# A change to a kernel

A Trainium2 kernel in raw Bass. Each change is traced through the code before it is run; then its result is given, and at the end why.

## The inputs

From the reference program:

~~~python
kernel_name = 'mk_gnn_resnorm_d4_gnn_r32_c984d5'
~~~

The reference program's inputs, by name, type and shape:

~~~text
x: float32 [3125, 32]
src: int32 [100000]
dst: int32 [100000]
edge_type_86: int32 [100000]
L0_gnn_weight: float32 [16, 32, 32]
L0_gnn_w_comp: float32 [86, 16]
L0_gnn_self_loop_weight: float32 [32, 32]
L0_gnn_A1_w: float32 [32, 32]
L0_gnn_A1_b: float32 [32]
L0_gnn_A2_w: float32 [32, 32]
L0_gnn_A2_b: float32 [32]
L0_gnn_rel_emb: float32 [86, 32]
L2_gnn_attn_w: float32 [64]
~~~

## The kernel

This version passes the check below. Parts that the changes do not touch are left out, as marked.

~~~python
from contextlib import ExitStack
from math import sqrt
import concourse.bass as bass
from concourse import mybir
F32, I32 = mybir.dt.float32, mybir.dt.int32
BF16, F16, FP8, U8 = mybir.dt.bfloat16, mybir.dt.float16, mybir.dt.float8e4, mybir.dt.uint8
ALU, ACT, AX = mybir.AluOpType, mybir.ActivationFunctionType, mybir.AxisListType
P = 128
NODES, FEAT = 3125, 32
BLOCKS = -(-NODES // P)
NODES_PAD = BLOCKS * P
EDGES = 100000
TILES = -(-EDGES // P)
RELS, BASES = 86, 16
ROW = 64
BANK = 512
CHUNKS = [(c, min(BANK, NODES - c)) for c in range(0, NODES, BANK)]
PER_BANK = BANK // ROW
STEPS, ALPHA = 10, 0.1
# ... lines 20 to 23 left out
GROUP = 16
GROUPS = -(-NODES // GROUP)
SLOTS = 5
WINDOW = SLOTS * P
PART = 7
UNROLL = 2 * PART
TURNS = GROUPS // UNROLL
# ... lines 31 to 36 stand in the diff
PER_ROW = EDGES // ROWS_CHECKED
RUNS = PER_ROW // RUN
EDGES_PAD = -(-(EDGES + WINDOW) // P) * P
NOWHERE = NODES_PAD - 1
assert NOWHERE >= (GROUPS + AHEAD) * GROUP
ROWS_BY_SCALAR = 3
PAIRS = BLOCKS * GROUP
assert TURNS * UNROLL == GROUPS and PAIRS <= BANK and WINDOW % RUN == 0
MIXES = BASES + 1
REL_COLS = FEAT + BASES
MIXES_AT_ONCE = 4
MIX_STEPS = -(-MIXES // MIXES_AT_ONCE)
# ... lines 49 to 54 stand in the diff
def rows_of(b):
    return min(P, NODES - b * P)
class Chain:
    def __init__(self, eng, sem):
        self.eng, self.sem, self.count, self.loops = eng, sem, 0, []
    def value(self):
        total = self.count
        for var, per_turn, _, _ in self.loops:
            total = var * per_turn + total
        return total
    def link(self, instruction):
        self.step(instruction)
        self.wait()
    def step(self, instruction):
# ... lines 69 to 72 left out
    def enter(self, var, turns, per_turn):
        self.loops.append((var, per_turn, turns, self.count))
    def leave(self):
        _, per_turn, turns, start = self.loops.pop()
        assert self.count - start == per_turn, (self.count - start, per_turn)
        self.count = start + turns * per_turn
class Carver:
    def __init__(self, whole, words):
        self.whole, self.words, self.at = whole, words, 0
    def cut(self, cols, dt=F32, n=P, n0=0):
        size = {F32: 4, I32: 4, BF16: 2, F16: 2, FP8: 1}[dt]
        words = -(-cols * size // 4)
        ap = self.whole[n0:n0 + n, self.at:self.at + words]
        self.at += words
        assert self.at <= self.words, (self.at, self.words)
        return (ap if dt == F32 else ap.bitcast(dt))[:, 0:cols]
def gnn(nc, x_pad, edges, weight, w_comp, w_comp_t, self_loop, a1_t, a2_t, rel_emb, attn_w, out):
    ctx = ExitStack()
    with ctx:
        def sb(name, shape, dt=F32):
            return ctx.enter_context(nc.sbuf_tensor(name, shape, dt))
        def sem(name):
            return ctx.enter_context(nc.semaphore(name))
        feat_table = nc.dram_tensor("feat_table", [NODES_PAD, ROW], F32, kind="Internal").ap()
        dst_table = nc.dram_tensor("dst_table", [NODES_PAD, FEAT], F32, kind="Internal").ap()
# ... lines 98 to 104 stand in the diff
        work = sb("work", [P, BLOCKS, FEAT])
        stat = sb("stat", [P, 4, BLOCKS])
        src_norm = sb("src_norm", [P, BLOCKS])
        dst_norm = sb("dst_norm", [P, BLOCKS])
        aggT_parts = sb("aggT", [FEAT + 1, SPAN + COLS])
        aggT = aggT_parts[:, SPAN:SPAN + COLS]
        a12 = sb("a12", [FEAT + 1, 2 * FEAT])
        wc = sb("wc", [BASES, RELS])
        wb = sb("wb", [BASES, FEAT * FEAT])
        sl = sb("sl", [FEAT, FEAT])
        attn = sb("attn", [P, 2 * FEAT])
        mix = sb("mix", [P, MIXES, FEAT])
        rel_side = sb("rel_side", [DST_AT, REL_COLS])
        ident = sb("ident", [P, P])
        ident_bf = sb("ident_bf", [P, P], BF16)
        ones = sb("ones", [P, P])
        eps = sb("eps", [P, 1])
        pair_no = sb("pair_no", [P, PAIRS], F16)
        row_no = sb("row_no", [P, P], BF16)
        dst_no = sb("dst_no", [P, GROUP], BF16)
        first_dst = sb("first_dst", [P, WINDOWS])
# ... lines 126 to 135 stand in the diff
        last_row = old.cut(BLOCKS * ROW).rearrange("p (b c) -> p b c", b=BLOCKS)
        lastT = old.cut(NODES_PAD, n=FEAT)
        last_edge = old.cut(BLOCKS * EDGE_COLS, I32).rearrange("p (b c) -> p b c", b=BLOCKS)
        rel_rows = old.cut(REL_ROW, n=RELS)
        last_no, last_src = old.cut(BLOCKS, I32), old.cut(BLOCKS, I32)
# ... lines 141 to 146 stand in the diff
        xT = prep.cut(NODES_PAD, n=FEAT + 1)
        checked = prep.cut(PER_ROW * EDGE_COLS, I32, n=ROWS_CHECKED).rearrange("p (e c) -> p e c", c=EDGE_COLS)
        unsorted = prep.cut(PER_ROW, n=ROWS_CHECKED)
# ... lines 150 to 162 left out
        dst_off, pair_of, row_f, rel_f, score, weight_e = [per_slot() for _ in range(6)]
        coeff = sweep.cut(UNROLL * SLOTS * MIXES).rearrange("p (u k m) -> p u k m", u=UNROLL, k=SLOTS)
        xp = sweep.cut(PART * SLOTS * ROW).rearrange("p (u k c) -> p u k c", u=PART, k=SLOTS)
# ... lines 166 to 174 left out
        turn_fp8 = sweep.cut(2 * BLOCKS * SPAN, FP8)
        turn_adj = turn_fp8.rearrange("p (h b n) -> p h b n", h=2, b=BLOCKS)
        turn_bytes = turn_fp8.bitcast(U8).rearrange("p (h b n) -> p h b n", h=2, b=BLOCKS)
# ... lines 178 to 187 stand in the diff
        spread_of = dense.cut(4)
        keep_at = dense.at
        row1, row2 = dense.cut(NODES), dense.cut(NODES)
        shared_at = dense.at
        diag1, diag2 = dense.cut(NODES_PAD), dense.cut(NODES_PAD)
        dense.at = keep_at
        top = dense.cut(NODES)
        dense.at = shared_at
        PIECES = [(0, 2 * BANK), (2 * BANK, 2 * BANK), (4 * BANK, NODES - 4 * BANK)]
        EXP_BUFFERS = 4
        exps = dense.cut(EXP_BUFFERS * 2 * PIECES[-1][1]).rearrange("p (s e c) -> p s e c", s=EXP_BUFFERS, e=2)
# ... lines 199 to 201 left out
        ps = ctx.enter_context(nc.psum_tensor("ps", [P, 8 * BANK], F32))
        def ps_block(b, cols, n=P, first_bank=0):
            at = first_bank * BANK + b * ROW
            return ps[0:n, at:at + cols]
        def ps_blocks(cols, b0, b1, n=P):
            return ps[0:n, b0 * ROW:b1 * ROW].rearrange("p (b c) -> p b c", c=ROW)[:, :, 0:cols]
        RUNS_AT = 7 * BANK
        inputs_loaded = sem("inputs_loaded")
        constants_made = sem("constants_made")
        cleared = sem("cleared")
        side_loaded = sem("side_loaded")
        vector_steps = sem("vector_steps")
        xT_out, xT_ready = sem("xT_out"), sem("xT_ready")
# ... lines 215 to 232 left out
        sync_turns, tensor_turns = sem("sync_turns"), sem("tensor_turns")
        sweep_steps, scalar_turns = sem("sweep_steps"), sem("scalar_turns")
        flags_counted, flags_summed = sem("flags_counted"), sem("flags_summed")
# ... lines 236 to 243 stand in the diff
        level_ready, diag1_ready, diag2_ready = sem("level_ready"), sem("diag1_ready"), sem("diag2_ready")
        row1_out, row2_out = sem("row1_out"), sem("row2_out")
        row1_copied, row2_copied = sem("row1_copied"), sem("row2_copied")
# ... lines 247 to 270 left out
        summed = [p for p in range(6) if p != P_MAX]
        nth_sum = {p: n + 1 for n, p in enumerate(summed)}
# ... lines 273 to 284 left out
        def _(sp):
# ... lines 286 to 359 left out
        def _(pool):
# ... lines 361 to 426 left out
        def _(pe):
            pe.wait_ge(inputs_loaded, 16 * LOADS)
            pe.wait_ge(constants_made, CONSTANTS)
            for b in range(BLOCKS):
                mm = nc.tensor.matmul(ps[0:FEAT, b * P:(b + 1) * P], x[:, b, :], ident[:], start=True, stop=True)
                if b % 4 == 3 or b == BLOCKS - 1:
                    mm.then_inc(xT_out, 1)
            pe.wait_ge(cleared, 2)
            for b in range(BLOCKS):
                if b % 4 == 0:
                    pe.wait_ge(xT_ready, b // 4 + 1)
                mm = nc.tensor.matmul(ps_block(b, 2 * FEAT), xT[:, b * P:(b + 1) * P], a12[:], start=True, stop=True)
                if b % PER_BANK == PER_BANK - 1 or b == BLOCKS - 1:
                    mm.then_inc(projected, 1)
# ... lines 441 to 443 left out
            def run_sweep():
                for s, n in ((pairs_used, 2), (mixed_used, UNROLL), (per_edge_out, UNROLL), (moved_out, 1)):
                    pe.sem_inc(s, n)
                def transpose_side(i, u):
                    pe.wait_ge(side_hot_ready, i * UNROLL + (u + 1))
                    pe.wait_ge(side_hotT_copied, i * UNROLL + (u + 1))
                    for k in range(SLOTS):
                        mm = nc.tensor.matmul(ps[0:SIDE, TURNED + k * P:TURNED + (k + 1) * P],
                                              side_hot[:, u % UNROLL, k, :], ident_bf[:], start=True, stop=True)
                    mm.then_inc(side_hotT_out, 1)
                def fetch_per_edge(i, u):
# ... lines 455 to 459 left out
                    for k in range(SLOTS):
                        for j in range(3):
                            mm = nc.tensor.matmul(ps[:, FETCHED + k * REL_COLS:FETCHED + (k + 1) * REL_COLS],
                                                  side_hotT[:, u % 2, k * P:(k + 1) * P], side[:, s, j, :],
                                                  start=(j == 0), stop=(j == 2))
                    mm.then_inc(per_edge_out, 1)
                def count_pairs(i, u):
# ... lines 467 to 470 left out
                    for k in range(SLOTS):
                        mm = nc.tensor.matmul(ps[:, at:at + PAIRS], row_hot[:, u % 2, k, :], pair_hot[:, u % 2, k, :],
                                              start=(k == 0), stop=(k == SLOTS - 1))
                    mm.then_inc(pairs_used, 1)
                def sum_mixed(i, u):
# ... lines 476 to 478 left out
                    for k in range(SLOTS):
                        q = k % 4
                        mm = nc.tensor.matmul(ps[q * FEAT:(q + 1) * FEAT, at:at + GROUP * MIXES],
                                              xp[:, u % PART, k, 0:FEAT], mixed[:, u % 2, k].rearrange("p d m -> p (d m)"),
                                              start=(k < 4), stop=(k + 4 >= SLOTS), tile_position=(0, q * FEAT))
                    mm.then_inc(mixed_used, 1)
                def times_bases(i, h, mixes):
# ... lines 486 to 488 left out
                    for m in mixes:
                        mm = nc.tensor.matmul(ps[0:FEAT, MOVED:MOVED + SPAN], mix[:, m, :], sumsT[:, at:at + SPAN, m],
                                              start=(m == 0), stop=(m == MIXES - 1))
                    if m == MIXES - 1:
                        mm.then_inc(moved_out, 1)
# ... lines 494 to 498 left out
                with pe.Fori(0, TURNS) as i:
                    for u in range(UNROLL):
                        fetch_per_edge(i, u + 1)
                        transpose_side(i, u + 2)
                        if 1 <= u % PART <= MIX_STEPS:
                            first = (u % PART - 1) * MIXES_AT_ONCE
                            times_bases(i, u // PART - 1, range(first, min(first + MIXES_AT_ONCE, MIXES)))
# ... lines 506 to 511 left out
            def run_dense():
                def to_nodes(cols, nth):
                    for b in range(BLOCKS):
                        if b % 4 == 0:
                            pe.wait_ge(layer_copied, (nth - 1) * len(CHUNKS) + b // 4 + 1)
# ... lines 517 to 555 stand in the diff
                    mm = nc.tensor.matmul(ps[0:n, b * P:(b + 1) * P], top[:, b * P:b * P + n], ident[:],
                                          start=True, stop=True)
                    if b % 4 == 3 or b == BLOCKS - 1:
                        mm.then_inc(d_top_out, 1)
                for at, w in CHUNKS:
# ... lines 561 to 563 left out
                for c, (at, w) in enumerate(CHUNKS):
# ... lines 565 to 568 left out
                pe.wait_ge(row2_copied, len(CHUNKS))
                for nth, buf, b, at, w in exp_pieces():
                    pe.wait_ge(soft_ready, nth + 1)
                    for c in range(0, w, BANK):
                        cw = min(BANK, w - c)
                        mm = nc.tensor.matmul(ps[0:FEAT + 1, at + c:at + c + cw], agg[:, b, :],
                                              exps[:, buf, 1, c:c + cw], start=(b == 0), stop=(b == BLOCKS - 1))
# ... lines 576 to 583 stand in the diff
                                          start=True, stop=True)
                mm.then_inc(relations_out, 1)
                pe.sem_inc(tile_done, 1)
                def edge_sums(p, tile):
                    cols = SUM_COLS[p]
                    for c, w in CHUNKS:
                        nc.tensor.matmul(ps[0:cols, c:c + w], zeros[:, 0:cols], zeros[:, 0:w], start=True, stop=False)
                    with pe.Fori(0, TILES) as t:
                        pe.wait_ge(tile_ready, t + tile + 1)
                        for c, w in CHUNKS:
                            mm = nc.tensor.matmul(ps[0:cols, c:c + w], val[:, 0:cols], hot[:, c:c + w],
                                                  start=False, stop=False)
                        mm.then_inc(tile_done, 1)
                    for c, w in CHUNKS:
                        mm = nc.tensor.matmul(ps[0:cols, c:c + w], zeros[:, 0:cols], zeros[:, 0:w], start=False, stop=True)
                    mm.then_inc(sums_out, 1)
                def to_nodes(p, nth):
                    pe.wait_ge(sums_copied, nth)
                    cols = SUM_COLS[p]
                    for b in range(BLOCKS):
                        mm = nc.tensor.matmul(ps_block(b, cols, rows_of(b)), aggT[0:cols, b * P:b * P + rows_of(b)],
                                              ident[0:cols, 0:cols], start=True, stop=True)
                    mm.then_inc(nodes_out, 1)
                def top_to_nodes(nth):
                    pe.wait_ge(top_ready, nth)
                    for b in range(BLOCKS):
                        n = rows_of(b)
                        mm = nc.tensor.matmul(ps[0:n, b * P:(b + 1) * P], top_g[:, b * P:b * P + n], ident[:],
                                              start=True, stop=True)
                    mm.then_inc(top_out, 1)
                for p in range(P_PROP):
# ... lines 615 to 618 left out
                    if p == P_REL:
# ... lines 620 to 622 left out
                        for b in range(BLOCKS):
                            mm = nc.tensor.matmul(ps[0:FEAT, b * P:(b + 1) * P], last_row[:, b, 0:FEAT], ident[:],
                                                  start=True, stop=True)
                        mm.then_inc(lastT_out, 1)
                        pe.wait_ge(lastT_ready, 1)
                        for b in range(BLOCKS):
                            mm = nc.tensor.matmul(ps_block(b, FEAT), lastT[:, b * P:(b + 1) * P], sl[:],
                                                  start=True, stop=True)
                        mm.then_inc(current_out, 1)
# ... lines 632 to 639 left out
        def _(act):
# ... lines 641 to 643 left out
            for nth, c in enumerate(range(0, NODES_PAD, BANK)):
                w = min(BANK, NODES_PAD - c)
                act.wait_ge(xT_out, nth + 1)
                a.copy(xT[0:FEAT, c:c + w], ps[0:FEAT, c:c + w]).then_inc(xT_ready, 1)
# ... lines 648 to 654 left out
            def run_sweep():
# ... lines 656 to 658 left out
                def make_rows(i, u):
# ... lines 660 to 663 left out
                    for k in range(ROWS_BY_SCALAR):
                        last = a.activation(row_hot[:, h, k, :], row_no[:], ACT.Square, bias=row_f[:, s, k:k + 1],
                                            scale=-1.0)
                    last.then_inc(row_distances, 1)
# ... lines 668 to 670 left out
                def copy_side(i, u):
                    act.wait_ge(side_hotT_out, i * UNROLL + (u + 1))
                    act.wait_ge(per_edge_out, i * UNROLL + (u + UNROLL - 1))
                    a.copy(side_hotT[:, u % 2, :], ps[0:SIDE, TURNED:TURNED + WINDOW]).then_inc(side_hotT_copied, 1)
# ... lines 675 to 700 left out
                def move_adj(i, h):
                    act.wait_ge(adj_copied, i * UNROLL + (h * PART + PART + 2))
                    act.sem_inc(scalar_turns, 1)
                    a.activation(adj_bytes[:, :, bass.ds(i * (2 * SPAN) + h * SPAN, SPAN)], turn_bytes[:, h],
                                 ACT.Copy).then_inc(adj_moved, 1)
                def move_sums(i, h):
                    act.wait_ge(moved_out, i * 2 + (h + 3))
                    act.sem_inc(scalar_turns, 1)
                    a.copy(aggT_parts[0:FEAT, bass.ds(i * (2 * SPAN) + (h + 1) * SPAN, SPAN)],
# ... lines 710 to 717 left out
                with act.Fori(0, TURNS) as i:
# ... lines 719 to 731 left out
                move_sums(TURNS, -1)
            def run_dense():
                def root(nth):
# ... lines 735 to 749 stand in the diff
                     .then_inc(degree_out, 1)
                    act.wait_ge(degree_out, b + 1)
                act.wait_ge(level_ready, 1)
                for b in range(BLOCKS):
                    a.activation(diag1[:, b * P:(b + 1) * P], ident[:], ACT.Copy, scale=level[:, b:b + 1])\
                     .then_inc(diag1_ready, 1)
                for c, (at, w) in enumerate(CHUNKS):
                    act.wait_ge(row1_out, c + 1)
                    a.copy(row1[:, at:at + w], ps[:, at:at + w]).then_inc(row1_copied, 1)
                act.wait_ge(row2_copied, len(CHUNKS))
# ... lines 760 to 763 left out
                    a.activation(exps[:, buf, 1, 0:w], row2[:, at:at + w], ACT.Exp, bias=s_src_small[:, b:b + 1])\
                     .then_inc(exps_ready, 1)
                root(3)
# ... lines 767 to 775 stand in the diff
                    act.wait_ge(score_out, t + 1)
                    nc.scalar.activation(score_g[:, 1:2], score_g[:, 0:1], ACT.Tanh, scale=1.0 / sqrt(FEAT))\
                       .then_inc(weight_out, 1)
                for n in (1, 2):
                    act.wait_ge(root_in, n)
                    nc.scalar.activation(stat[:, 2, :], stat[:, 1, :], ACT.Sqrt, bias=eps[:], scale=1.0 / FEAT)\
                       .then_inc(root_out, 1)
                with act.Fori(0, TILES) as t:
# ... lines 784 to 786 left out
                nc.scalar.activation(stat[:, 2, :], stat[:, 1, :], ACT.Sqrt, bias=eps[:], scale=1.0 / FEAT)\
                   .then_inc(root_out, 1)
                act.wait_ge(root_in, 4)
                nc.scalar.activation(src_norm[:], src_norm[:], ACT.Sqrt).then_inc(root_out, 1)
                nc.scalar.activation(dst_norm[:], dst_norm[:], ACT.Sqrt).then_inc(root_out, 1)
                act.wait_ge(root_in, 5)
                nc.scalar.activation(stat[:, 2, :], stat[:, 1, :], ACT.Sqrt, bias=eps[:], scale=1.0 / FEAT)\
# ... lines 794 to 796 left out
        def _(dve):
            v = nc.vector
            chain = Chain(dve, vector_steps)
            link = chain.link
            def spread(per_node, cols):
                return per_node.unsqueeze(2).to_broadcast([P, BLOCKS, cols])
            def norm_start(link):
                link(v.tensor_reduce(stat[:, 0, :], x[:], AX.X, ALU.add))
                link(v.tensor_scalar(stat[:, 0, :], stat[:, 0, :], -1.0 / FEAT, None, ALU.mult))
# ... lines 806 to 811 left out
            def split(link, whole, rest, to):
                link(v.tensor_copy(to[0], whole))
                link(v.tensor_tensor(rest, whole, to[0], ALU.subtract))
                link(v.tensor_copy(to[1], rest))
                link(v.tensor_tensor(to[2], rest, to[1], ALU.subtract))
# ... lines 817 to 828 left out
            link(v.tensor_tensor(below, run_last.unsqueeze(1).to_broadcast(n),
                                 first_dst[0:ROWS_CHECKED, :].unsqueeze(2).to_broadcast(n), ALU.is_lt))
            link(v.tensor_reduce(runs_below[:, 0:WINDOWS], below, AX.X, ALU.add))
            dve.sem_inc(runs_counted, 1)
            dve.wait_ge(dst_rows_made, 1)
            rest = split_rest.rearrange("p (b f) -> p b f", b=BLOCKS)
            split(link, dst_rows[:], rest, [q_parts[:, :, j, :] for j in range(3)])
            dve.sem_inc(parts_split, 1)
            dve.wait_ge(side_loaded, 32)
            split(link, rel_side[:], split_rest[0:DST_AT, 0:REL_COLS], [rel_parts[:, j, :] for j in range(3)])
# ... lines 839 to 841 left out
            link(v.tensor_tensor(flag_parts[0:1, 1:2], found[:, 1:2], found[:, 0:1], ALU.subtract))
            span = unsorted[0:1, 0:GROUPS]
            link(v.tensor_tensor(span, found[:, 1:GROUPS + 1], found[:, 0:GROUPS], ALU.subtract))
            link(v.tensor_reduce(flag_parts[0:1, 1:2], span, AX.X, ALU.max))
# ... lines 846 to 853 left out
            def run_sweep():
                chain = Chain(dve, sweep_steps)
                link, step = chain.link, chain.step
                link(v.memset(side, 0.0))
# ... lines 858 to 863 stand in the diff
                def decode(i, h):
                    own = slice(h * PART, (h + 1) * PART)
                    for u in range(h * PART, (h + 1) * PART):
# ... lines 867 to 869 left out
                    step(v.tensor_scalar(block_of, src, 7, None, ALU.logical_shift_right))
                    step(v.tensor_scalar(row_of, src, P - 1, None, ALU.bitwise_and))
                    step(v.tensor_copy(rel_f[:, own, :], rel))
                    step(v.tensor_tensor(coeff[:, own, :, BASES], dst, after, ALU.not_equal))
                    step(v.tensor_tensor(off, dst, first_dst[:, bass.ds(i * UNROLL + h * PART, PART)].unsqueeze(2)
                                         .to_broadcast([P, PART, SLOTS]), ALU.subtract))
                    chain.wait()
                    step(v.tensor_copy(row_f[:, own, :], row_of))
                    step(v.tensor_scalar(hot, off, 0.0, None, ALU.is_ge))
                    chain.wait()
                    step(v.scalar_tensor_tensor(out=hot, in0=off, scalar=float(GROUP), in1=hot,
                                                op0=ALU.is_lt, op1=ALU.mult))
                    step(v.scalar_tensor_tensor(out=pair, in0=block_of, scalar=float(GROUP), in1=off,
                                                op0=ALU.mult, op1=ALU.add))
                    chain.wait()
                    step(v.scalar_tensor_tensor(out=pair, in0=pair, scalar=1.0, in1=hot, op0=ALU.add, op1=ALU.mult))
                    step(v.scalar_tensor_tensor(out=off, in0=off, scalar=1.0, in1=hot, op0=ALU.add, op1=ALU.mult))
                    chain.wait()
                    n = [P, PART * SLOTS, GROUP]
                    link(v.tensor_tensor(side_hot[:, own, :, DST_AT:SIDE].rearrange("p u k d -> p (u k) d"),
                                         dst_no[:].unsqueeze(1).to_broadcast(n),
                                         off.rearrange("p u k -> p (u k)").unsqueeze(2).to_broadcast(n), ALU.is_equal))
# ... lines 892 to 898 left out
                def make_pairs(i, u):
                    s, h = u % UNROLL, u % 2
                    dve.wait_ge(pairs_used, i * UNROLL + (u + 1))
                    for k in range(SLOTS):
                        if k >= ROWS_BY_SCALAR:
                            v.tensor_scalar(row_hot[:, h, k, :], row_no[:], row_f[:, s, k:k + 1], None, ALU.is_equal)
                        last = v.tensor_scalar(pair_hot[:, h, k, :], pair_no[:], pair_of[:, s, k:k + 1], None,
                                               ALU.is_equal)
                    last.then_inc(pairs_ready, 1)
                def score_edges(i, u):
# ... lines 909 to 911 left out
                    v.tensor_reduce(score[:, u, :], product, AX.X, ALU.add).then_inc(score_ready, 1)
                def make_mixed(i, u):
# ... lines 914 to 920 left out
                    v.tensor_tensor(mixed[:, u % 2], side_hot[:, u, :, DST_AT:SIDE].unsqueeze(3).to_broadcast(n),
                                    coeff[:, u].unsqueeze(2).to_broadcast(n), ALU.mult).then_inc(mixed_ready, 1)
# ... lines 923 to 927 left out
                with dve.Fori(0, TURNS) as i:
# ... lines 929 to 942 left out
                    chain.leave()
                dve.wait_ge(moved_copied, 2 * TURNS + 2)
                link(v.tensor_reduce(flag_parts[:, 1:2], square_sums, AX.X, ALU.max))
# ... lines 946 to 950 left out
            def run_dense():
                chain = Chain(dve, dense_steps)
                link = chain.link
# ... lines 954 to 958 left out
                def to_agg(cols, nth):
                    dve.wait_ge(layer_nodes, nth)
                    for b in range(0, BLOCKS - 1, PER_BANK):
                        link(v.tensor_copy(agg[:, b:b + PER_BANK, 0:cols], ps_blocks(cols, b, b + PER_BANK)))
                    n = rows_of(BLOCKS - 1)
                    link(v.tensor_copy(agg[0:n, BLOCKS - 1:BLOCKS, 0:cols], ps_blocks(cols, BLOCKS - 1, BLOCKS, n)))
# ... lines 965 to 998 stand in the diff
                    link(v.tensor_tensor(work[:], x[:], w, ALU.mult))
                    link(v.tensor_reduce(to, work[:], AX.X, ALU.add))
                own_scores(0, s_src)
                link(v.tensor_reduce(spread_of[:, 0:1], s_src, AX.X, ALU.max, apply_absolute_value=True))
# ... lines 1003 to 1005 left out
                link(v.reciprocal(spread_of[:, 3:4], spread_of[:, 2:3]))
                link(v.tensor_scalar(s_max, s_src, spread_of[:, 3:4], 0.75, ALU.mult, ALU.add))
                link(v.tensor_scalar(top, adj[:, 0, 0:NODES], s_max[:, 0:1], None, ALU.min))
                for b in range(1, BLOCKS):
                    link(v.scalar_tensor_tensor(out=top, in0=adj[:, b, 0:NODES], scalar=s_max[:, b:b + 1], in1=top,
# ... lines 1011 to 1014 left out
                link(v.tensor_copy(agg[:, :, 0:FEAT], x[:]))
                link(v.memset(agg[:, :, FEAT:FEAT + 1], 1.0))
                for c in range(len(CHUNKS)):
                    b0, b1, n = chunk_blocks(c)
                    dve.wait_ge(d_top_out, c + 1)
                    link(v.tensor_reduce(s_max[0:n, b0:b1], ps[0:n, b0 * P:b1 * P].rearrange("p (b c) -> p b c", c=P),
                                         AX.X, ALU.max))
                link(v.tensor_scalar(s_max, s_max, -0.75, spread_of[:, 2:3], ALU.add, ALU.mult))
                link(v.tensor_tensor(s_max, s_max, s_dst, ALU.add))
                link(v.scalar_tensor_tensor(out=s_max, in0=s_max, scalar=SLOPE, in1=s_max, op0=ALU.mult, op1=ALU.max))
                link(v.tensor_tensor(level, s_dst, s_max, ALU.subtract))
                dve.sem_inc(level_ready, 1)
                link(v.scalar_tensor_tensor(out=s_dst, in0=s_dst, scalar=SLOPE, in1=s_max, op0=ALU.mult,
                                            op1=ALU.subtract))
                for b in range(BLOCKS):
                    v.tensor_scalar(diag2[:, b * P:(b + 1) * P], ident[:], s_dst[:, b:b + 1], None, ALU.mult)\
                     .then_inc(diag2_ready, 1)
                for c, (at, w) in enumerate(CHUNKS):
                    dve.wait_ge(row2_out, c + 1)
                    v.tensor_copy(row2[:, at:at + w], ps[:, at:at + w]).then_inc(row2_copied, 1)
                def mask(nth, buf, b, at, w):
                    dve.wait_ge(larger_ready, nth + 1)
                    v.scalar_tensor_tensor(out=exps[:, buf, 1, 0:w], in0=exps[:, buf, 0, 0:w], scalar=1.0,
                                           in1=adj[:, b, at:at + w], op0=ALU.min, op1=ALU.mult)\
                     .then_inc(soft_ready, 1)
                before = None
                for piece in exp_pieces():
# ... lines 1042 to 1045 left out
                    if before:
                        mask(*before)
                    before = piece
                mask(*before)
                dve.wait_ge(soft_used, len(PIECES) * BLOCKS)
                for at, w in CHUNKS:
                    v.tensor_copy(aggT[:, at:at + w], ps[0:FEAT + 1, at:at + w]).then_inc(layer_copied, 1)
                to_agg(FEAT + 1, 2)
                link(v.tensor_scalar(stat[:, 0, :], agg[:, :, FEAT], 1e-30, None, ALU.max))
                link(v.reciprocal(stat[:, 1, :], stat[:, 0, :]))
                link(v.tensor_tensor(work[:], agg[:, :, 0:FEAT], spread(stat[:, 1, :], FEAT), ALU.mult))
                link(v.tensor_tensor(x[:], x[:], work[:], ALU.add))
                layer_norm(3)
                dve.wait_ge(degree_out, BLOCKS)
# ... lines 1060 to 1092 stand in the diff
            def run_general():
                chain = Chain(dve, general_steps)
                link = chain.link
                def layer_norm(_, roots):
# ... lines 1097 to 1100 left out
                def sums_to_nodes(p, nth):
                    cols = SUM_COLS[p]
                    dve.wait_ge(sums_out, nth)
                    for c, w in CHUNKS:
                        link(v.tensor_copy(aggT[0:cols, c:c + w], ps[0:cols, c:c + w]))
                    dve.sem_inc(sums_copied, 1)
                    dve.wait_ge(nodes_out, nth)
                    for b in range(0, BLOCKS, PER_BANK):
                        e = min(b + PER_BANK, BLOCKS - 1)
                        if e > b:
                            link(v.tensor_copy(agg[:, b:e, 0:cols], ps_blocks(cols, b, e)))
                    n = rows_of(BLOCKS - 1)
                    link(v.tensor_copy(agg[0:n, BLOCKS - 1:BLOCKS, 0:cols], ps_blocks(cols, BLOCKS - 1, BLOCKS, n)))
                def top_to_nodes(nth):
                    dve.sem_inc(top_ready, 1)
                    dve.wait_ge(top_out, nth)
                    for b in range(BLOCKS):
                        n = rows_of(b)
                        link(v.tensor_reduce(stat[0:n, 3, b:b + 1], ps[0:n, b * P:(b + 1) * P], AX.X, ALU.max))
# ... lines 1120 to 1216 left out
                with dve.Fori(0, TILES) as t:
# ... lines 1218 to 1220 left out
                    link(v.tensor_tensor(score_g[:, 0:1], score_g[:, 3:4], dst_row[:, 1:2], ALU.subtract))
# ... lines 1222 to 1227 left out
                    chain.leave()
                sums_to_nodes(P_SOFT, nth_sum[P_SOFT])
                link(v.tensor_scalar(stat[:, 0, :], agg[:, :, FEAT:FEAT + 1].rearrange("p b c -> p (b c)"), 1e-30, None,
                                     ALU.max))
                link(v.reciprocal(stat[:, 1, :], stat[:, 0, :]))
                link(v.tensor_tensor(work[:], agg[:, :, 0:FEAT], spread(stat[:, 1, :], FEAT), ALU.mult))
                link(v.tensor_tensor(x[:], x[:], work[:], ALU.add))
# ... lines 1235 to 1237 left out
                with dve.Fori(0, TILES) as t:
                    chain.enter(t, TILES, 2)
# ... lines 1240 to 1243 left out
                    chain.leave()
                sums_to_nodes(P_OUTDEG, nth_sum[P_OUTDEG])
                link(v.tensor_scalar(src_norm[:], agg[:, :, 0:1].rearrange("p b c -> p (b c)"), 1.0, None, ALU.max))
                dve.sem_inc(root_in, 1)
                dve.wait_ge(root_out, 5)
                link(v.reciprocal(stat[:, 0, :], src_norm[:]))
# ... lines 1250 to 1256 stand in the diff
                PER_STEP = 3 * TILES + len(CHUNKS) + 4 + 3
                with dve.Fori(0, STEPS) as s:
                    chain.enter(s, STEPS, PER_STEP)
                    dve.wait_ge(rows_in_cleared, s + 1)
                    dve.sem_inc(vector_turns, 1)
# ... lines 1262 to 1268 stand in the diff
                link(v.tensor_tensor(x[:], x[:], work[:], ALU.add))
                layer_norm(5, 6)
                dve.sem_inc(result_ready, 1)
# ... lines 1272 to 1278 left out
def kernel(**inputs):
# ... lines 1280 to 1287 left out
    for c, name in enumerate(("src", "dst", "edge_type_86")):
# ... lines 1289 to 1311 left out
~~~

## The check

Each version is built for the chip and then run in the instruction-level simulator with its race detector on. The run must end, and the outputs must be finite and agree with the reference within bounds. A version can fail by a data race, a semaphore race, a deadlock, NaN or inf, wrong values, a read of memory that it has not written, or a refusal by the build. The simulator fills memory that was never written with NaN and refuses most reads of bytes that still belong to an earlier tile. The race detector takes semaphore waits and drains, with what follows from them, as order. Queue order serves between TensorE's matmuls and transposes, except in the row-tile case below; on another engine it does not order a compute instruction's write after an earlier compute instruction's read, whatever the distance. It also counts as data races, when nothing orders them, two engines on one PSUM bank and 32-partition quadrant, reads included; two matmuls from different row tiles of one tiling mode into one bank and quadrant; and two Pool instructions in which different Q7 cores both read or both write the same 16 partitions, the cores being counted from each operand's start partition. A wait on an engine's compute instruction covers its earlier compute instructions. Most reads of SBUF or PSUM bytes last written under another tensor's name are refused, padding included.

## Change 1, to the kernel above

~~~diff
--- before.py
+++ after.py
@@ -31,6 +31,7 @@
 AHEAD = 2
 SPAN = PART * GROUP
 COLS = GROUPS * GROUP
+ADJ_COLS = BLOCKS * P
 WINDOWS = GROUPS + PART
 RUN = 20
 ROWS_CHECKED = 125
@@ -49,6 +50,12 @@
 DST_AT = 96
 SIDE = DST_AT + GROUP
 ADJ_MAX = 16
+PARTS = 2 * FEAT + 1
+PART_SCALE = 128.0
+SET = 4
+SETS = -(-BLOCKS // SET)
+SUM_AT = 72
+EARLY = 5 * SET
 P_REL, P_SUM, P_MAX, P_SOFT, P_OUTDEG, P_PROP = range(6)
 ROWS_GATHERED = {P_REL: 3, P_SUM: 1, P_MAX: 2, P_SOFT: 2, P_OUTDEG: 0, P_PROP: 1}
 SUM_COLS = {P_REL: FEAT, P_SUM: FEAT + 1, P_SOFT: FEAT + 1, P_OUTDEG: 1, P_PROP: FEAT}
@@ -98,7 +105,6 @@
         dst_parts = nc.dram_tensor("dst_parts", [NODES_PAD + P, 3 * FEAT], BF16, kind="Internal").ap()
         rel_table = nc.dram_tensor("rel_table", [RELS, REL_ROW], F32, kind="Internal").ap()
         x = sb("x", [P, BLOCKS, FEAT])
-        x0 = sb("x0", [P, BLOCKS, FEAT])
         rows = sb("rows", [P, BLOCKS, ROW])
         dst_rows = sb("dst_rows", [P, BLOCKS, FEAT])
         agg = sb("agg", [P, BLOCKS, FEAT + 1])
@@ -126,10 +132,10 @@
         flags = sb("flags", [1, 2], I32)
         window_at = sb("window_at", [1, WINDOWS], I32)
         flag_parts = sb("flag_parts", [P, 4])
-        ADJ_WORDS = -(-BLOCKS * COLS // 4)
+        ADJ_WORDS = -(-BLOCKS * ADJ_COLS // 4)
         adj_words = sb("adj_words", [P, ADJ_WORDS])
-        adj = adj_words[:, :].bitcast(FP8)[:, 0:BLOCKS * COLS].rearrange("p (b n) -> p b n", b=BLOCKS)
-        adj_bytes = adj_words[:, :].bitcast(U8)[:, 0:BLOCKS * COLS].rearrange("p (b n) -> p b n", b=BLOCKS)
+        adj = adj_words[:, :].bitcast(FP8)[:, 0:BLOCKS * ADJ_COLS].rearrange("p (b n) -> p b n", b=BLOCKS)
+        adj_bytes = adj_words[:, :].bitcast(U8)[:, 0:BLOCKS * ADJ_COLS].rearrange("p (b n) -> p b n", b=BLOCKS)
         old = Carver(adj_words, ADJ_WORDS)
         node_no, hot, top_g = old.cut(NODES), old.cut(NODES), old.cut(NODES)
         rel_row, prod_g = old.cut(REL_ROW), old.cut(FEAT * FEAT).rearrange("p (o i) -> p o i", o=FEAT)
@@ -141,6 +147,7 @@
         zeros = old.cut(BANK)
         edge, src_row, dst_row = old.cut(EDGE_COLS, I32), old.cut(ROW), old.cut(FEAT)
         score_g, edge_no, val = old.cut(4), old.cut(1), old.cut(FEAT + 1)
+        start_g = old.cut(BLOCKS * FEAT).rearrange("p (b f) -> p b f", b=BLOCKS)
         ARENA = 21650
         arena = sb("arena", [P, ARENA])
         prep = Carver(arena, ARENA)
@@ -178,10 +185,9 @@
         square_sums = sweep.cut(GROUPS + 1)
         COUNTS, TURNED, FETCHED, MIXED, MOVED = [bank * BANK for bank in (0, 2, 4, 5, 7)]
         dense = Carver(arena, ARENA)
-        parts = dense.cut(2 * BLOCKS * P, BF16).rearrange("p (s b c) -> p s b c", s=2, b=BLOCKS)
-        fold = dense.cut(FEAT + 1, n=3 * FEAT + 1)
-        chunkT = dense.cut(2 * BANK, n=3 * FEAT + 1).rearrange("p (s c) -> p s c", s=2)
-        fresh = dense.cut(2 * 4 * FEAT).rearrange("p (s b f) -> p s b f", s=2, b=4)
+        parts = dense.cut(2 * BLOCKS * (PARTS + 1), F16).rearrange("p (s b c) -> p s b c", s=2, b=BLOCKS)
+        restart = dense.cut(BLOCKS * FEAT).rearrange("p (b f) -> p b f", b=BLOCKS)
+        keep, unscale = dense.cut(BLOCKS), dense.cut(BLOCKS)
         counted = dense.cut(NODES, BF16)
         src_count = dense.cut(BLOCKS)
         s_src, s_src_small, s_dst, s_max, level = [dense.cut(BLOCKS) for _ in range(5)]
@@ -236,8 +242,7 @@
         dense_steps = sem("dense_steps")
         layer_sums, layer_nodes, layer_copied = sem("layer_sums"), sem("layer_nodes"), sem("layer_copied")
         d_root_in, d_root_out = sem("d_root_in"), sem("d_root_out")
-        parts_ready, chunk_out, chunk_copied = sem("parts_ready"), sem("chunk_out"), sem("chunk_copied")
-        fold_out, fold_taken = sem("fold_out"), sem("fold_taken")
+        parts_ready, set_summed = sem("parts_ready"), sem("set_summed")
         degree_out = sem("degree_out")
         range_in, range_out = sem("range_in"), sem("range_out")
         d_top_ready, d_top_out = sem("d_top_ready"), sem("d_top_out")
@@ -517,39 +522,23 @@
                         mm = nc.tensor.matmul(ps_block(b, cols, rows_of(b)), aggT[0:cols, b * P:b * P + rows_of(b)],
                                               ident[0:cols, 0:cols], start=True, stop=True)
                     mm.then_inc(layer_nodes, 1)
-                def fold_chunk(c, before, parity):
-                    pe.wait_ge(chunk_copied, before + (c + 1))
-                    pe.wait_ge(fold_taken, before + (c + 1))
-                    at = CHUNKS[c][0]
-                    for b in range(at // P, min(at // P + 4, BLOCKS)):
-                        n = rows_of(b)
-                        col = (4 + parity) * BANK + (b * P - at) // P * ROW
-                        mm = nc.tensor.matmul(ps[0:n, col:col + FEAT + 1],
-                                              chunkT[:, parity, b * P - at:b * P - at + n], fold,
-                                              start=True, stop=True)
-                    mm.then_inc(fold_out, 1)
-                def neighbour_sum(before, half):
-                    early = 5 * 4
-                    order = [(0, 0, early), (1, 0, early), (0, early, BLOCKS), (1, early, BLOCKS)]
-                    order += [(c, 0, BLOCKS) for c in range(2, len(CHUNKS))]
-                    for step, (c, b0, b1) in enumerate(order):
-                        at, w = CHUNKS[c]
-                        for b in range(b0, b1):
-                            if c == 0 and b % 4 == 0:
-                                pe.wait_ge(parts_ready, before + (b // 4 + 1))
-                                pe.sem_inc(tensor_turns, 1)
-                            bank = c % 4 * BANK
-                            mm = nc.tensor.matmul(ps[:, bank:bank + w], parts[:, half, b, :], adj[:, b, at:at + w],
-                                                  start=(b == 0), stop=(b == BLOCKS - 1))
-                        if b1 == BLOCKS:
-                            mm.then_inc(chunk_out, 1)
-                            if c:
-                                fold_chunk(c - 1, before, (c - 1 + half * len(CHUNKS)) % 2)
-                    c = len(CHUNKS) - 1
-                    fold_chunk(c, before, (c + half * len(CHUNKS)) % 2)
-                pe.sem_inc(fold_taken, 2)
+                def neighbour_sum(before, half, cols):
+                    for n in range(SETS):
+                        blocks = range(n * SET, min((n + 1) * SET, BLOCKS))
+                        spans = [(0, EARLY), (EARLY, BLOCKS)] if n == 0 else [(0, BLOCKS)]
+                        for first, last in spans:
+                            for j in blocks:
+                                at = (half * SET + j % SET) * BANK + n * SUM_AT
+                                for b in range(first, last):
+                                    if n == 0 and j == 0 and b % SET == 0:
+                                        pe.wait_ge(parts_ready, before + (b // SET + 1))
+                                        pe.sem_inc(tensor_turns, 1)
+                                    mm = nc.tensor.matmul(ps[:, at:at + cols], adj[:, b, j * P:(j + 1) * P],
+                                                          parts[:, half, b, 0:cols],
+                                                          start=(b == 0), stop=(b == BLOCKS - 1))
+                        mm.then_inc(set_summed, 1)
                 to_nodes(FEAT, 1)
-                neighbour_sum(0, 1)
+                neighbour_sum(0, 1, PARTS)
                 pe.wait_ge(d_top_ready, 1)
                 for b in range(BLOCKS):
                     n = rows_of(b)
@@ -576,8 +565,8 @@
                     mm.then_inc(soft_used, 1)
                 to_nodes(FEAT + 1, 2)
                 with pe.Fori(0, STEPS // 2) as s:
-                    neighbour_sum(s * (2 * len(CHUNKS)) + len(CHUNKS), 0)
-                    neighbour_sum(s * (2 * len(CHUNKS)) + 2 * len(CHUNKS), 1)
+                    neighbour_sum(s * (2 * SETS) + SETS, 0, 2 * FEAT)
+                    neighbour_sum(s * (2 * SETS) + 2 * SETS, 1, 2 * FEAT)
             def run_general():
                 for c in range(FEAT * FEAT // BANK):
                     mm = nc.tensor.matmul(ps[0:RELS, c * BANK:(c + 1) * BANK], wc[:], wb[:, c * BANK:(c + 1) * BANK],
@@ -735,15 +724,7 @@
                     act.wait_ge(d_root_in, nth)
                     a.activation(stat[:, 2, :], stat[:, 1, :], ACT.Sqrt, bias=eps[:], scale=1.0 / FEAT)\
                      .then_inc(d_root_out, 1)
-                def copy_chunks(before, first=False, half=0):
-                    for c, (at, w) in enumerate(CHUNKS):
-                        act.wait_ge(chunk_out, before + (c + 1))
-                        if not (first and c < 2):
-                            act.wait_ge(fold_out, before + (c - 1))
-                        a.copy(chunkT[:, (c + half * len(CHUNKS)) % 2, 0:w],
-                               ps[0:3 * FEAT + 1, c % 4 * BANK:c % 4 * BANK + w]).then_inc(chunk_copied, 1)
                 root(1)
-                copy_chunks(0, True, 1)
                 root(2)
                 for b in range(BLOCKS):
                     a.activation(counted, adj[:, b, 0:NODES], ACT.Copy, accum_out=src_count[:, b:b + 1])\
@@ -767,9 +748,6 @@
                 act.wait_ge(d_root_in, 4)
                 a.activation(src_norm[:], src_norm[:], ACT.Sqrt)
                 a.activation(dst_norm[:], dst_norm[:], ACT.Sqrt).then_inc(d_root_out, 1)
-                with act.Fori(0, STEPS // 2) as s:
-                    copy_chunks(s * (2 * len(CHUNKS)) + len(CHUNKS), half=0)
-                    copy_chunks(s * (2 * len(CHUNKS)) + 2 * len(CHUNKS), half=1)
                 root(5)
             def run_general():
                 with act.Fori(0, TILES) as t:
@@ -858,6 +836,7 @@
                 link(v.tensor_copy(side[0:DST_AT], rel_parts.unsqueeze(1).to_broadcast([DST_AT, UNROLL, 3, REL_COLS])))
                 dve.sem_inc(cleared, 1)
                 link(v.memset(square_sums, 0.0))
+                link(v.memset(adj_bytes[:, :, COLS:ADJ_COLS], 0))
                 link(v.memset(sumsT[:, SPAN:2 * SPAN, :], 0.0))
                 dve.sem_inc(score_ready, UNROLL)
                 dve.sem_inc(mixed_ready, 1)
@@ -965,34 +944,34 @@
                 def chunk_blocks(c):
                     b0 = CHUNKS[c][0] // P
                     return b0, min(b0 + 4, BLOCKS), P if c + 1 < len(CHUNKS) else rows_of(BLOCKS - 1)
-                def folded(c, parity, cols):
-                    b0, b1, n = chunk_blocks(c)
-                    at = (4 + parity) * BANK
-                    return ps[0:n, at:at + (b1 - b0) * ROW].rearrange("p (b c) -> p b c", c=ROW)[:, :, 0:cols]
-                def split_nodes(half, b0, b1, n, whole, rest):
-                    split(link, whole, rest, [parts[0:n, half, b0:b1, j * FEAT:(j + 1) * FEAT] for j in range(3)])
-                    dve.sem_inc(parts_ready, 1)
+                def set_blocks(n):
+                    return n * SET, min((n + 1) * SET, BLOCKS)
+                def summed(n, half, cols):
+                    b0, b1 = set_blocks(n)
+                    banks = ps[:, half * SET * BANK:(half + 1) * SET * BANK].rearrange("p (k c) -> p k c", c=BANK)
+                    return banks[:, 0:b1 - b0, n * SUM_AT + cols.start:n * SUM_AT + cols.stop]
+                def both_parts(n, half):
+                    return summed(n, half, slice(0, 2 * FEAT)).rearrange("p k (h f) -> p k f h", h=2)
+                HIGH, LOW, COUNT = slice(0, FEAT), slice(FEAT, 2 * FEAT), slice(2 * FEAT, PARTS)
                 dve.sem_inc(layer_copied, len(CHUNKS))
-                link(v.memset(parts, 0.0))
-                link(v.memset(parts[:, :, :, 3 * FEAT:3 * FEAT + 1], 1.0))
-                link(v.memset(fold, 0.0))
-                for q in range(0, 3 * FEAT, FEAT):
-                    link(v.tensor_copy(fold[q:q + FEAT, 0:FEAT], ident[q:q + FEAT, q:q + FEAT]))
-                link(v.memset(fold[3 * FEAT:3 * FEAT + 1, FEAT:FEAT + 1], 1.0))
+                link(v.memset(parts[:, 1, :, COUNT], 1.0))
                 to_agg(FEAT, 1)
                 link(v.tensor_scalar(work[:], agg[:, :, 0:FEAT], 0.0, None, ALU.max))
                 link(v.tensor_tensor(x[:], x[:], work[:], ALU.add))
                 layer_norm(1)
-                for c in range(len(CHUNKS)):
-                    b0, b1, _ = chunk_blocks(c)
-                    split_nodes(1, b0, b1, P, x[:, b0:b1, :], work[:, b0:b1, :])
-                for c in range(len(CHUNKS)):
-                    b0, b1, n = chunk_blocks(c)
-                    dve.wait_ge(fold_out, c + 1)
-                    link(v.tensor_copy(agg[0:n, b0:b1, :], folded(c, (c + len(CHUNKS)) % 2, FEAT + 1)))
-                    dve.sem_inc(fold_taken, 1)
-                link(v.tensor_scalar(dst_norm[:], agg[:, :, FEAT], 1.0, None, ALU.max))
-                link(v.tensor_tensor(x[:], x[:], agg[:, :, 0:FEAT], ALU.add))
+                for n in range(SETS):
+                    b0, b1 = set_blocks(n)
+                    link(v.tensor_scalar(parts[:, 1, b0:b1, HIGH], x[:, b0:b1, :], PART_SCALE, None, ALU.mult))
+                    link(v.scalar_tensor_tensor(out=parts[:, 1, b0:b1, LOW], in0=x[:, b0:b1, :], scalar=PART_SCALE,
+                                                in1=parts[:, 1, b0:b1, HIGH], op0=ALU.mult, op1=ALU.subtract))
+                    dve.sem_inc(parts_ready, 1)
+                for n in range(SETS):
+                    b0, b1 = set_blocks(n)
+                    dve.wait_ge(set_summed, n + 1)
+                    link(v.tensor_reduce(work[:, b0:b1, :], both_parts(n, 1), AX.X, ALU.add))
+                    link(v.scalar_tensor_tensor(out=x[:, b0:b1, :], in0=work[:, b0:b1, :], scalar=1.0 / PART_SCALE,
+                                                in1=x[:, b0:b1, :], op0=ALU.mult, op1=ALU.add))
+                    link(v.tensor_scalar(dst_norm[:, b0:b1].unsqueeze(2), summed(n, 1, COUNT), 1.0, None, ALU.max))
                 layer_norm(2)
                 def own_scores(half, to):
                     w = attn[:, half * FEAT:(half + 1) * FEAT].unsqueeze(1).to_broadcast([P, BLOCKS, FEAT])
@@ -1060,33 +1039,38 @@
                 link(v.tensor_scalar(src_norm[:], src_count, 1.0, None, ALU.max))
                 dve.sem_inc(d_root_in, 1)
                 dve.wait_ge(d_root_out, 4)
+                link(v.tensor_scalar(unscale, src_norm[:], 1.0 / PART_SCALE, None, ALU.mult))
                 link(v.reciprocal(stat[:, 0, :], src_norm[:]))
-                link(v.tensor_copy(src_norm[:], stat[:, 0, :]))
-                link(v.reciprocal(stat[:, 0, :], dst_norm[:]))
-                link(v.tensor_scalar(dst_norm[:], stat[:, 0, :], 1.0 - ALPHA, None, ALU.mult))
-                link(v.tensor_scalar(x0[:], x[:], ALPHA, None, ALU.mult))
+                link(v.tensor_scalar(src_norm[:], stat[:, 0, :], PART_SCALE, None, ALU.mult))
+                link(v.reciprocal(keep, dst_norm[:]))
+                link(v.scalar_tensor_tensor(out=keep, in0=keep, scalar=1.0 - ALPHA, in1=stat[:, 0, :],
+                                            op0=ALU.mult, op1=ALU.mult))
                 link(v.tensor_tensor(work[:], x[:], spread(src_norm[:], FEAT), ALU.mult))
-                for c in range(len(CHUNKS)):
-                    b0, b1, _ = chunk_blocks(c)
-                    split_nodes(0, b0, b1, P, work[:, b0:b1, :], fresh[:, 0, 0:b1 - b0, :])
+                link(v.tensor_scalar(restart, work[:], ALPHA, None, ALU.mult))
+                def split_set(n, half):
+                    b0, b1 = set_blocks(n)
+                    link(v.tensor_copy(parts[:, half, b0:b1, HIGH], work[:, b0:b1, :]))
+                    link(v.tensor_tensor(parts[:, half, b0:b1, LOW], work[:, b0:b1, :], parts[:, half, b0:b1, HIGH],
+                                         ALU.subtract))
+                    dve.sem_inc(parts_ready, 1)
+                for n in range(SETS):
+                    split_set(n, 0)
                 def propagate(before, half):
-                    for c in range(len(CHUNKS)):
-                        b0, b1, n = chunk_blocks(c)
-                        per_node = [n, b1 - b0, FEAT]
-                        new, scaled, rest = work[0:n, b0:b1, :], fresh[0:n, 0, 0:b1 - b0, :], fresh[0:n, 1, 0:b1 - b0, :]
-                        dve.wait_ge(fold_out, before + (c + 1))
-                        link(v.tensor_tensor(new, folded(c, (c + half * len(CHUNKS)) % 2, FEAT),
-                                             dst_norm[0:n, b0:b1].unsqueeze(2).to_broadcast(per_node), ALU.mult))
-                        dve.sem_inc(fold_taken, 1)
-                        link(v.tensor_tensor(new, new, x0[0:n, b0:b1, :], ALU.add))
-                        link(v.tensor_tensor(scaled, new, src_norm[0:n, b0:b1].unsqueeze(2).to_broadcast(per_node),
+                    for n in range(SETS):
+                        b0, b1 = set_blocks(n)
+                        new = work[:, b0:b1, :]
+                        dve.wait_ge(set_summed, before + (n + 1))
+                        link(v.tensor_reduce(new, both_parts(n, half), AX.X, ALU.add))
+                        link(v.tensor_tensor(new, new, keep[:, b0:b1].unsqueeze(2).to_broadcast([P, b1 - b0, FEAT]),
                                              ALU.mult))
-                        split_nodes(1 - half, b0, b1, n, scaled, rest)
+                        link(v.tensor_tensor(new, new, restart[:, b0:b1, :], ALU.add))
+                        split_set(n, 1 - half)
                 with dve.Fori(0, STEPS // 2) as s:
-                    chain.enter(s, STEPS // 2, 2 * 7 * len(CHUNKS))
-                    propagate(s * (2 * len(CHUNKS)) + len(CHUNKS), 0)
-                    propagate(s * (2 * len(CHUNKS)) + 2 * len(CHUNKS), 1)
+                    chain.enter(s, STEPS // 2, 2 * 5 * SETS)
+                    propagate(s * (2 * SETS) + SETS, 0)
+                    propagate(s * (2 * SETS) + 2 * SETS, 1)
                     chain.leave()
+                link(v.tensor_tensor(work[:], work[:], spread(unscale, FEAT), ALU.mult))
                 link(v.tensor_tensor(x[:], x[:], work[:], ALU.add))
                 layer_norm(5)
                 dve.sem_inc(result_ready, 1)
@@ -1250,7 +1234,7 @@
                 link(v.tensor_copy(src_norm[:], stat[:, 0, :]))
                 link(v.reciprocal(stat[:, 0, :], dst_norm[:]))
                 link(v.tensor_scalar(dst_norm[:], stat[:, 0, :], 1.0 - ALPHA, None, ALU.mult))
-                link(v.tensor_scalar(x0[:], x[:], ALPHA, None, ALU.mult))
+                link(v.tensor_scalar(start_g, x[:], ALPHA, None, ALU.mult))
                 link(v.tensor_copy(work[:], x[:]))
                 link(v.tensor_tensor(rows[:, :, 0:FEAT], work[:], spread(src_norm[:], FEAT), ALU.mult))
                 dve.sem_inc(table_ready[P_PROP], 1)
@@ -1262,7 +1246,7 @@
                     value_tiles(P_PROP)
                     sums_to_nodes(P_PROP, s + nth_sum[P_PROP])
                     link(v.tensor_tensor(work[:], agg[:, :, 0:FEAT], spread(dst_norm[:], FEAT), ALU.mult))
-                    link(v.tensor_tensor(work[:], work[:], x0[:], ALU.add))
+                    link(v.tensor_tensor(work[:], work[:], start_g, ALU.add))
                     link(v.tensor_tensor(rows[:, :, 0:FEAT], work[:], spread(src_norm[:], FEAT), ALU.mult))
                     dve.sem_inc(table_ready[P_PROP], 1)
                     chain.leave()
~~~

### Trace

1. The hunks in order.
 - Constants: `ADJ_COLS` = 25*128 = 3200, `PARTS` = 65, `SET` = 4, `SETS` = 7, `SUM_AT` = 72, `EARLY` = 20.
 - The `x0` tensor is removed.
 - `adj` and `adj_bytes` widen from 3136 to 3200 columns per block.
 - `start_g` is cut from `old`, 800 words.
 - Dense arena: `parts` becomes F16 [P, 2, 25, 66]. `fold`, `chunkT` and `fresh` go; `restart`, `keep` and `unscale` come.
 - Semaphores: `chunk_out`, `chunk_copied`, `fold_out` and `fold_taken` go; `set_summed` comes.
 - TensorE: `neighbour_sum` now has adjacency blocks stationary and `parts` moving, with output in banks 4*half to 4*half+3.
 - ScalarE: `copy_chunks` is removed at all three call sites.
 - Sweep: a memset of `adj_bytes[:, :, COLS:ADJ_COLS]`.
 - VectorE dense: `summed`, `both_parts`, `split_set`, a new `propagate`, a new scaling.
 - General path: `x0` is replaced by `start_g`.

2. Space. The adjacency grows from 19600 to 20000 words, 400 words per partition, while `x0` frees 800. In the dense arena `parts` shrinks from 3200 to 1650 words, and the 800+25+25 new words replace 33+1024+256 removed ones. The arena prefix therefore gets shorter. `old` gains 800 words against 400 more available; `REL_ROW` and `EDGE_COLS` are on lines left out, so its exact total cannot be formed. The printed large cuts are 9375+1024+1600+3200+512+800 = 16511, which leaves about 3400 for two `REL_ROW` cuts and small items. No overflow follows from the printed lines.

3. Are the new adjacency columns written before being read? TensorE reads `adj[:, b, j * P:(j + 1) * P]`, whose last block covers 3072 to 3199. `move_adj` writes 224 columns a turn over 14 turns, so 0 to 3135. The memset writes 3136 to 3199 in the same `adj_words` tensor. It is a linked step early in the sweep, and `parts_ready` is incremented by the same VectorE much later. This closes.

4. Are the parts written? For half 1, `HIGH` and `LOW` are written for every set and `COUNT` is memset to 1.0. Columns 0 to 64 are read with `PARTS`, and column 65 is never read. Half 0 is read with `2 * FEAT` columns only, all written by `split_set(n, 0)`. The waits: block 0 needs `parts_ready` 1 and block 24 needs 7, which seven increments supply. In the loop, `before` is 7 then 14 at s=0, and 63 then 70 at s=4. The initial splits bring the count to 14, and each `propagate` adds 7. No deadlock shows.

5. Operand legality. The matmul pairs fp8 stationary [128,128] with F16 moving [128,65], and neither is fp32. The output is fp32. The largest column is 6*72+64 = 496, below 512, so each output stays in one bank. `both_parts` is a partition dim plus (k, f, h) read from PSUM, the only PSUM input of the `tensor_reduce`. Its output `work` is F32. In `scalar_tensor_tensor` both inputs are SBUF tensors starting at partition 0. Nothing is found here.

6. Do the accumulation groups disturb each other? For n=0 the order is j=0..3 over b 0..19, then j=0..3 over b 20..24. The four open groups lie in four different banks. For n=1, j=4 starts in the bank of j=0 at column 72. The Trainium skill's PSUM page says a `first_mm` clears the bits of the whole bank but not data, and the group of j=0 is already closed. Its sums stay intact, so the values hold.

7. Who reads those banks, and when? TensorE's only waits in `neighbour_sum` are under `if n == 0 and j == 0 and b % SET == 0`. After `mm.then_inc(set_summed, 1)` for n=0 it goes straight on to n=1. First call, `neighbour_sum(0, 1, PARTS)`:
 - n=0 writes banks 4,5,6,7 at columns 0 to 64 and `set_summed` becomes 1.
 - n=1 writes banks 4,5,6,7 at columns 72 to 136: 100 matmuls, no wait.
 - VectorE meanwhile passes `dve.wait_ge(set_summed, n + 1)` with value 1 and runs `tensor_reduce(work[:, b0:b1, :], both_parts(0, 1), ...)`. This reads `ps[:, half * SET * BANK:(half + 1) * SET * BANK]`, columns 0 to 63 of banks 4 to 7, on all 128 partitions.
 
 Bytes are disjoint, but bank and quadrants are the same. Is there any semaphore by which TensorE's n=1 matmuls wait for that read? `parts_ready` has already reached 7 before VectorE's summing loop begins, and it is not awaited for n>0. `fold_taken` and `chunk_copied` are gone. In the other direction VectorE waits only for set 0, not for set 1. Nothing orders the two.

8. Middle and last trips. At n=3, VectorE reads columns 216 to 279 of banks 4 to 7 while set 4 writes columns 288 onwards in them. At n=6 only block 24 is present, so bank 4 alone is written while set 5 in banks 4 to 7 is read. The same holds in `propagate(…, 0)` on banks 0 to 3. The half switch separates successive steps, not successive sets within one step. The `COUNT` read in `dst_norm` has the same exposure.

9. Would timing hide it? Set 1 begins in bank 4 immediately, and the reduce of set 0 has bank 4 first in its pattern. The same PSUM page says a different address in the same bank and quadrant still collides, and calls for guarding by bank × quadrant. Queue order does not reach across engines.

10. Remaining places. Reuse of `parts` is ordered: `split_set(0, 0)` inside `propagate(…, 1)` follows `set_summed` of half 1's first set, and TensorE issues and completes all half-0 matmuls before it. Bank reuse between steps: half 0 is rewritten only after `parts_ready` from the half-1 propagate, which follows all half-0 reads. The chain count is five links per set, 2*5*7 = 70 a turn, matching `2 * 5 * SETS`. Algebra: `work` carries 128*h/src_norm; `keep` is 0.9/(dst_norm*src_norm); `restart` is 0.1 of the start; `unscale` is src_norm/128. These agree with the old recurrence. In F16, 128 times a layer-normed value stays far from overflow.

11. Weighing. Space, initialisation, counts and values close. The one fault is TensorE writing set n+1 into the four banks from which VectorE reads set n, with no wait. It is first met at the first neighbour sum of the dense path and is present on every schedule. The forecast is a data race by PSUM bank conflict.

Verdict before the run: it fails with a data race (chance of passing: 4 in 100).

### Result

The version failed with a data race.

~~~text
PsumBankConflict: PSUM bank conflict (core 0): DVE READ(ps) and the earlier PE WRITE(ps) both use PSUM bank 4, partitions 0-31, and nothing orders them: the earlier instruction is PE instruction #6604 and engine DVE is only synchronized with PE instructions through #6580.
Prior Instruction I-2385 :  PE Matmult out=[dt.float32@ps_set+2120:[[4096, 128], [1, 65]]] in=[dt.float16@arena_set+3168:[[43300, 128], [1, 65]], dt.float8e4@adj_words_set+74112:[[80000, 128], [1, 128]]] start_tensor_calc=False stop_tensor_calc=False tile_size=(128, 128) tile_position=(0, 0) 
Current Instruction I-6616 : DVE TensorReduce wait:S[set_summed]>=1 out=[dt.float32@work_set:[[800, 128], [1, 128]]] in=[dt.float32@ps_set+2048:[[4096, 128], [512, 4], [1, 32], [32, 2]]] op=AluOpType.add axis=AxisListType.X  update:S[dense_steps]++1
~~~

## Trying a fix

Steps 7 to 9 found this fault. PE #6604 writes columns 72 to 136 of bank 4 (`ps_set+2120`) for set 1, while the DVE reduce of set 0 reads from `ps_set+2048`, ordered only through #6580. Alternate bank groups and a wait for the read two sets back are needed.

~~~diff
--- before.py
+++ after.py
@@ -244,4 +244,5 @@
         d_root_in, d_root_out = sem("d_root_in"), sem("d_root_out")
         parts_ready, set_summed = sem("parts_ready"), sem("set_summed")
+        set_taken = sem("set_taken")
         degree_out = sem("degree_out")
         range_in, range_out = sem("range_in"), sem("range_out")
@@ -525,9 +526,10 @@
                 def neighbour_sum(before, half, cols):
                     for n in range(SETS):
+                        pe.wait_ge(set_taken, before + (n + 1))
                         blocks = range(n * SET, min((n + 1) * SET, BLOCKS))
                         spans = [(0, EARLY), (EARLY, BLOCKS)] if n == 0 else [(0, BLOCKS)]
                         for first, last in spans:
                             for j in blocks:
-                                at = (half * SET + j % SET) * BANK + n * SUM_AT
+                                at = ((n + half) % 2 * SET + j % SET) * BANK + n * SUM_AT
                                 for b in range(first, last):
                                     if n == 0 and j == 0 and b % SET == 0:
@@ -949,5 +951,6 @@
                 def summed(n, half, cols):
                     b0, b1 = set_blocks(n)
-                    banks = ps[:, half * SET * BANK:(half + 1) * SET * BANK].rearrange("p (k c) -> p k c", c=BANK)
+                    group = (n + half) % 2
+                    banks = ps[:, group * SET * BANK:(group + 1) * SET * BANK].rearrange("p (k c) -> p k c", c=BANK)
                     return banks[:, 0:b1 - b0, n * SUM_AT + cols.start:n * SUM_AT + cols.stop]
                 def both_parts(n, half):
@@ -955,4 +958,5 @@
                 HIGH, LOW, COUNT = slice(0, FEAT), slice(FEAT, 2 * FEAT), slice(2 * FEAT, PARTS)
                 dve.sem_inc(layer_copied, len(CHUNKS))
+                dve.sem_inc(set_taken, 2)
                 link(v.memset(parts[:, 1, :, COUNT], 1.0))
                 to_agg(FEAT, 1)
@@ -973,4 +977,5 @@
                                                 in1=x[:, b0:b1, :], op0=ALU.mult, op1=ALU.add))
                     link(v.tensor_scalar(dst_norm[:, b0:b1].unsqueeze(2), summed(n, 1, COUNT), 1.0, None, ALU.max))
+                    dve.sem_inc(set_taken, 1)
                 layer_norm(2)
                 def own_scores(half, to):
@@ -1062,4 +1067,5 @@
                         dve.wait_ge(set_summed, before + (n + 1))
                         link(v.tensor_reduce(new, both_parts(n, half), AX.X, ALU.add))
+                        dve.sem_inc(set_taken, 1)
                         link(v.tensor_tensor(new, new, keep[:, b0:b1].unsqueeze(2).to_broadcast([P, b1 - b0, FEAT]),
                                              ALU.mult))
~~~

Seven sets per step is odd, so `(n + half) % 2` alternates across step boundaries too. Set g waits for `set_taken` at g + 1: two initial counts plus the reads of sets 0 to g - 2, which DVE can always finish, so no deadlock arises. The link count stays at 70 a turn. Banks 0 to 3 now serve the first sum as well, after `parts_ready`. A second fault hidden behind the first remains the main risk. Chance of passing: 85 in 100.

The patched version passed the check.

The run confirms that alternate bank groups with `set_taken` clear every conflict the check sees; the patched version was not run on a chip. It cures the fault. "Alternate bank groups … are needed" is too strong: in one group, a wait for the previous set's read would also order them. Given up is part of the overlap between steps: a later step's first matmul now waits for the previous step's read of set 5. The matmuls over the first `EARLY` blocks can still overlap VectorE's remaining work on sets 5 and 6.

## Why change 1 failed

The deciding rule is the checker's, and the Trainium skill's PSUM page states it for hardware: order by bank and quadrant, not by address. Before the change `fold_chunk` waited for `chunk_copied` and `fold_taken`, so ScalarE's and VectorE's reads were finished before their banks were written again. Results on a chip may be harmed: the page measured `PSUM_COLLISION` and wrong reads for such overlaps.

The trace in hindsight. Step 7 decided it, with the banks, the columns and the missing wait before set 1; steps 8 and 9 hold too. The result settles that disjoint columns do not excuse the pair. The later pairs of step 8, the `COUNT` read and the `propagate` exposure were never reported one by one, since the run stopped at the first conflict; the patched version orders them all. Step 2 stayed partly open, since `REL_ROW` and `EDGE_COLS` are on left-out lines; the build accepted the total.

To carry over. When matmul results of several rounds are packed into columns of the same PSUM banks, check that the writer of the next round waits for the other engine's read of the previous one, by bank and quadrant, even where the columns are disjoint.
